# A change to a kernel

A Trainium2 kernel in raw Bass. Each change is traced through the code before it is run; then its result is given, and at the end why.

## The inputs

The reference program's inputs, by name, type and shape:

~~~text
L0_attn_a_resid: float32 [4, 1024, 256]
L0_attn_a_norm_w: float32 [256]
L0_attn_a_skip_w: float32 [512, 256]
L0_attn_a_in_w: float32 [512, 256]
L0_attn_a_conv_w: float32 [512, 4]
L0_attn_a_conv_b: float32 [512]
L0_attn_a_wd1: float32 [128, 512]
L0_attn_a_wd2: float32 [512, 128]
L0_attn_a_wd2_b: float32 [512]
L0_attn_a_wB: float32 [16, 512]
L0_attn_a_wC: float32 [16, 512]
L0_attn_a_A_log: float32 [512, 16]
L0_attn_a_W_D: float32 [512]
L0_attn_a_out_w: float32 [256, 512]
L0_attn_b_Wq: float32 [256, 256]
L0_attn_b_Wk: float32 [256, 256]
L0_attn_b_Wv: float32 [256, 256]
L0_attn_b_Wu: float32 [256, 256]
L0_attn_b_Wo: float32 [256, 256]
L0_ffn_W_q: float32 [256, 128]
L0_ffn_keys: float32 [2, 64, 64]
L0_ffn_down_embed: float32 [512, 256]
L0_ffn_up_embed: float32 [512, 256]
L0_ffn_gate_w: float32 [256, 1024]
L0_ffn_up_w: float32 [256, 1024]
L0_ffn_down_w: float32 [1024, 256]
~~~

## The kernel

This version passes the check below. Parts that the changes do not touch are left out, as marked.

~~~python
from contextlib import ExitStack
import numpy as np
import concourse.bass as bass
from concourse import mybir
FP32 = mybir.dt.float32
FP32R = mybir.dt.float32r
BF16 = mybir.dt.bfloat16
ALU = mybir.AluOpType
ACT = mybir.ActivationFunctionType
AX = mybir.AxisListType
P = 128
BATCH, SEQ, D = 4, 1024, 256
TOKENS = BATCH * SEQ
CHUNK = 512
CHUNKS = TOKENS // CHUNK
TILES = CHUNK // P
KD = D // P
E, N, R, TAPS = 512, 16, 128, 4
KE = E // P
EPS = 1e-5
EXP_LN_SET = "natural_log_exp_and_others"
def need(eng, sem, value):
    if isinstance(value, int) and value <= 0:
        return
    eng.wait_ge(sem, value)
class Chain:
    def __init__(self, eng, sem):
        self.eng, self.sem, self.base, self.k = eng, sem, 0, 0
    def link(self, ins):
        self.k += 1
        ins.then_inc(self.sem, 1)
        self.eng.wait_ge(self.sem, self.base + self.k)
# ... lines 33 to 38 left out
def in_time(ap):
    return ap.rearrange("x (b p h) -> x b h p", b=2, h=2)
PASSES = 2
PE_E = KE // PASSES
UNITS = PASSES * N
ALL_UNITS = CHUNKS * UNITS
def mamba(nc, res, dram):
    U_RING, C_RING, A_RING = 6, 8, 3
    ctx = ExitStack()
    with ctx:
        def sb(name, shape, dt=FP32):
            return ctx.enter_context(nc.sbuf_tensor("m_" + name, shape, dt))
        def sem(name):
            return ctx.enter_context(nc.semaphore("m_" + name))
        def ps(name, shape):
            return ctx.enter_context(nc.psum_tensor("m_" + name, shape, FP32))
        inw = sb("inw", [P, KD, E])
        skw = sb("skw", [P, KD, E])
        wd1 = sb("wd1", [P, KE, R])
        wd2 = sb("wd2", [P, E])
        wbc = sb("wbc", [P, KE, P])
        outw = sb("outw", [P, KE, D])
        normw = sb("normw", [P, KD])
        convw = sb("convw", [P, KE, TAPS])
# ... lines 63 to 68 stand in the diff
        pick = sb("pick", [P, 2 * N], FP32R)
        mhalf = sb("mhalf", [P, 2, TILES])
        nothing = sb("nothing", [P, KE, TAPS - 1])
        pause = sb("pause", [P, 2])
        stats = sb("stats", [P, TILES, 6])
        mv = sb("mv", [P, TILES, 2])
        sc = sb("sc", [P, 7, TILES])
# ... lines 76 to 140 stand in the diff
            b, i = PLACE[name, k]
            eng.wait_ge(full[b], i + 1)
        def wait_freed(eng, name, k):
            b, i = PLACE[name, k]
            eng.wait_ge(free[b], i + 1)
        def free_of(name, k):
            return free[PLACE[name, k][0]]
        def place(M):
            c, i = divmod(M, UNITS)
            return c, c % 2, i // N, i % N
        def pair(p):
            return slice(PE_E * p, PE_E * (p + 1))
        block = ctx.enter_context(nc.Block())
        @block.sync
        def _(sp):
            x_v = dram["x"].rearrange("b (s p h) d -> p (b s) (h d)", p=P, h=2)
            res_v = res[:, :, :].rearrange("p (s h) d -> p s (h d)", h=2)
            sp.dma_start(res_v[:, 0:2, :], x_v[:, 0:2, :]).then_inc(x_first, 16)
            sp.dma_start(normw[:, :], dram["norm_w"]).then_inc(w_in, 16)
            sp.dma_start(inw[:, :, :], dram["in_w"]).then_inc(w_in, 16)
            sp.dma_start(convw[:, :, :], dram["conv_w"]).then_inc(w_conv, 16)
# ... lines 162 to 176 stand in the diff
            def factors(k):
                pool.wait_ge(stats_ready, k + 1)
                need(pool, x_ready, k)
                pool.tensor_scalar(sc[:, 0, :], mv[:, :, 1], EPS, None, ALU.add)
                own.link(pool.tensor_scalar(sc[:, 1, :], mv[:, :, 1], 1.0 + EPS, EPS * EPS, ALU.mult, ALU.add))
                own.link(pool.tensor_tensor(sc[:, 2:4, :], sc[:, 0:2, :], mhalf[:, :, :], ALU.pow))
                pool.tensor_scalar(sc[:, 4, :], sc[:, 2, :], 1.0, None, ALU.add)
                own.link(pool.tensor_tensor(sc[:, 5:7, :], sc[:, 2:4, :],
                                            mv[:, :, 0].unsqueeze(1).to_broadcast([P, 2, TILES]), ALU.mult))
                pool.tensor_scalar(sc[:, 5:7, :], sc[:, 5:7, :], -1.0, None, ALU.mult).then_inc(factors_ready, 1)
            def times_x(k, e):
# ... lines 188 to 198 stand in the diff
            own.link(pool.memset(ident[:, :], 0.0))
            own.link(pool.affine_select(out=ident[:, :], in_=ident[:, :], compare_op=ALU.not_equal, fill=1.0,
                                        base=0, pattern=[[-1, P]], channel_multiplier=1))
            for row in (0, 64):
                own.link(pool.affine_select(out=pick32[:, :], in_=pick32[:, :], compare_op=ALU.not_equal, fill=1.0,
# ... lines 204 to 209 stand in the diff
            for M in range(ALL_UNITS):
                c, q, p, n = place(M)
                u = U[:, M % U_RING, :, :]
                pool.wait_ge(scan_done, PE_E * (M + 1))
# ... lines 214 to 228 stand in the diff
        def _(pe):
            def take(name, k):
                b, i = PLACE[name, k]
                need(pe, free[b], i)
# ... lines 233 to 276 stand in the diff
                    wait_freed(pe, "bc", c)
# ... lines 278 to 327 stand in the diff
            def part(name, k):
                q = k % 2
                if name == "norm":
                    act.wait_ge(factors_ready, k + 1)
                    for j in range(TILES):
                        last = nc.scalar.activation(rn[:, j, :], res[:, TILES * k + j, :], ACT.Identity,
                                                    bias=sc[:, 6, j:j + 1], scale=sc[:, 3, j:j + 1])
                    last.then_inc(rn_ready, 1)
                elif name == "double":
                    act.wait_ge(factors_ready, k + 1)
                    for j in range(TILES):
                        x = res[:, TILES * k + j, :]
                        last = nc.scalar.activation(x, x, ACT.Identity, bias=sc[:, 5, j:j + 1],
                                                    scale=sc[:, 4, j:j + 1])
                    last.then_inc(x_ready, 1)
                elif name[:4] == "turn":
                    d = int(name[4])
                    if d == 1:
                        edge = nothing[:, :, :]
# ... lines 347 to 367 stand in the diff
                    nc.scalar.activation(rT[:, :], bank(name, k), ACT.Copy).then_inc(free_of(name, k), 1)
# ... lines 369 to 390 stand in the diff
                c, q, p, n = place(s // PE_E)
                e = PE_E * p + s % PE_E
                if n == 0:
                    wait_freed(act, f"dt{e}", c)
# ... lines 395 to 445 stand in the diff
            def part(name, k):
                q = k % 2
                if name == "stats":
                    need(dve, factors_ready, k)
                    for j in range(TILES):
                        last = nc.vector.bn_stats(stats[:, j, :], res[:, TILES * k + j, :])
                    own.link(last)
# ... lines 453 to 488 stand in the diff
                    x = res[:, :, :].rearrange("p (s h) d -> p s (h d)", h=2)[:, 2 * k + int(name[3]), :]
                    nc.vector.tensor_tensor(x, x, bank(name, k), ALU.add).then_inc(free_of(name, k), 1)
            def mult(M):
                c, q, p, n = place(M)
                if n == 0:
                    dve.wait_ge(dx_ready, KE * c + PE_E * (p + 1))
                dve.wait_ge(B_full, M + 1)
                need(dve, nsum_done, M - U_RING + 1)
                nc.vector.tensor_tensor(U[:, M % U_RING, :, :], dx[:, q, pair(p), :],
                                        psB[:, :].unsqueeze(1).to_broadcast([P, PE_E, CHUNK]),
                                        ALU.mult).then_inc(mult_done, 1)
            def scan(M, j):
                c, q, p, n = place(M)
                s, e = PE_E * M + j, PE_E * p + j
                u = U[:, M % U_RING, j, :]
                if j == 0:
                    dve.wait_ge(mult_done, M + 1)
                    if q == 1 and n == 0:
                        dve.wait_ge(carry_ready, UNITS * (c // 2) + N * (p + 1))
                dve.wait_ge(dA_ready, s + 1)
                nc.vector.tensor_tensor_scan(u, dA[:, s % A_RING, :], u, carry[:, e, n:n + 1] if q else 0.0,
# ... lines 510 to 518 stand in the diff
                part(name, 0)
            mult(0)
            for M in range(ALL_UNITS):
                if M + 1 < ALL_UNITS:
# ... lines 523 to 536 stand in the diff
KM = (HIDDEN + EXPERTS) // P
KH = HIDDEN // P
ROWS = TOP * KEYS
assert ROWS == EXPERTS
UPPER = 2 * HIDDEN + EXPERTS
WEIGHTS = KD * UPPER + KM * D
PIECES = 4
FP32R = mybir.dt.float32r
class Shared:
    def __init__(self, sb):
        self.keyz = sb("keyz", [P, 2, 2, KEYS])
        self.weights = [sb(f"weights_{part}", [P, PIECES, WEIGHTS // PIECES], FP32R) for part in ("hi", "lo")]
        self.wq = sb("wq", [P, KD, P])
        self.ident = sb("ident", [P, P])
# ... lines 551 to 557 left out
        last = nc.vector.bn_stats(stats[:, j, :], res[:, TILES * c + j, :])
# ... lines 559 to 561 left out
        last = nc.vector.bn_aggr(mv4[:, j, :], stats[:, j, :])
    own.link(last)
    return nc.vector.tensor_copy(norms.mv[:, :, :].rearrange("p (c j) v -> p c j v", j=TILES)[:, c, :, :], mv4[:, :, :])
def ffn(nc, res, dram, name, shared, norms, first, out=None):
    ctx = ExitStack()
    with ctx:
        def sb(what, shape, dt=FP32):
            return ctx.enter_context(nc.sbuf_tensor(f"{name}_{what}", shape, dt))
        z = [sb("z_hi", [P, KD, CHUNK], FP32R), sb("z_lo", [P, KD, CHUNK], FP32R)]
        QT = sb("QT", [P, CHUNKS, CHUNK])
        ffn_queries(nc, res, dram, name + "q", shared, norms, first, z, QT)
        ffn_layers(nc, res, name + "l", shared, norms, first, z, QT, out)
def ffn_queries(nc, res, dram, name, shared, norms, first, z, QT):
    ctx = ExitStack()
    with ctx:
        def sb(what, shape, dt=FP32):
            return ctx.enter_context(nc.sbuf_tensor(f"{name}_{what}", shape, dt))
        def sem(what):
            return ctx.enter_context(nc.semaphore(f"{name}_{what}"))
        def ps(what, shape):
            return ctx.enter_context(nc.psum_tensor(f"{name}_{what}", shape, FP32))
        keyz, weights, wq, ident = shared.keyz, shared.weights, shared.wq, shared.ident
        whole = sb("whole", [P, PIECES, WEIGHTS // PIECES]) if first else None
        mhalf = sb("mhalf", [P, TILES])
        pause = sb("pause", [P, 2])
        stats = sb("stats", [P, TILES, 6])
        mv4 = sb("mv4", [P, TILES, 2])
# ... lines 589 to 595 stand in the diff
        hi_ready, z_high, z_low = sem("hi_ready"), sem("z_high"), sem("z_low")
        dve_own, pool_own = sem("dve_own"), sem("pool_own")
        def low(eng, i):
            eng.wait_ge(hi_ready, i + 1)
            eng.tensor_tensor(weights[1][:, i, :], whole[:, i, :], weights[0][:, i, :].bitcast(FP32), ALU.subtract)
        block = ctx.enter_context(nc.Block())
        @block.sync
        def _(sp):
            if first:
                sp.dma_start(wq[:, :, :], dram["W_q"]).then_inc(w_q, 16)
                for i in range(PIECES):
                    sp.dma_start(whole[:, i, :], dram["ffn_w"][:, i, :]).then_inc(w_piece[i], 16)
                sp.wait_ge(keyz_clear, 1)
                sp.dma_start(keyz[0:64, :, 0, :], dram["keys"]).then_inc(w_keys, 16)
                sp.dma_start(keyz[64:128, :, 1, :], dram["keys"]).then_inc(w_keys, 16)
                sp.wait_ge(w_keys, 32)
        @block.gpsimd
        def _(pool):
# ... lines 614 to 620 left out
            pool.memset(pause[:, 1:2], 0.0).then_inc(const_ready, 1)
            pool.wait_ge(const_ready, 1)
            for c in range(CHUNKS):
                at = slice(TILES * c, TILES * (c + 1))
                pool.wait_ge(var_ready, c + 1 if first else 1)
                pool.tensor_tensor(norms.inv[:, at, 0], norms.var[:, at], mhalf[:, :], ALU.pow).then_inc(inv_ready, 1)
# ... lines 627 to 629 left out
        def _(pe):
            pe.wait_ge(const_ready, 1)
# ... lines 632 to 644 left out
            if first:
                pe.wait_ge(w_q, 16)
# ... lines 647 to 656 left out
        def _(act):
            def fetch(c, q):
                act.wait_ge(turn_full, c + 1)
                nc.scalar.activation(zT[:, q, :, :], psT[:, q, :, :], ACT.Copy).then_inc(zT_ready, 1)
            def keep_queries(c, q):
                act.wait_ge(q_full, c + 1)
                nc.scalar.activation(in_time(QT[:, c, :]), psQ[:, q, :].rearrange("x (b h p) -> x b h p", b=2, h=2),
                                     ACT.Copy).then_inc(QT_ready, 1)
            def high(i):
                nc.scalar.activation(weights[0][:, i, :], whole[:, i, :], ACT.Copy).then_inc(hi_ready, 1)
            fetch(0, 0)
            nc.scalar.activation(z[0][:, :, :], psT[:, 0, :, :], ACT.Copy).then_inc(z_high, 1)
# ... lines 669 to 673 left out
            for i in range(PIECES):
# ... lines 675 to 677 left out
                if first:
                    act.wait_ge(w_piece[i], 16)
# ... lines 680 to 682 left out
        def _(dve):
            own = Chain(dve, dve_own)
            def statistics(c):
                own.link(token_statistics(nc, own, norms, res, stats, mv4, pause, c))
                per_chunk = norms.var[:, :].rearrange("p (c j) -> p c j", j=TILES)
                nc.vector.tensor_scalar(per_chunk[:, c, :], mv4[:, :, 1], EPS, None, ALU.add).then_inc(var_ready, 1)
# ... lines 689 to 700 left out
            else:
                nc.vector.tensor_scalar(norms.var[:, :], norms.mv[:, :, 1], EPS, None, ALU.add).then_inc(var_ready, 1)
# ... lines 703 to 724 left out
def ffn_layers(nc, res, name, shared, norms, first, z, QT, out):
    ctx = ExitStack()
    with ctx:
        def sb(what, shape, dt=FP32):
            return ctx.enter_context(nc.sbuf_tensor(f"{name}_{what}", shape, dt))
        def sem(what):
            return ctx.enter_context(nc.semaphore(f"{name}_{what}"))
        def ps(what, shape):
            return ctx.enter_context(nc.psum_tensor(f"{name}_{what}", shape, FP32))
        keyz, weights, ident = shared.keyz, shared.weights, shared.ident
        pause = sb("pause", [P, 5])
        stats = sb("stats", [P, TILES, 6])
# ... lines 737 to 746 left out
        W = sb("W", [P, TILES, TOP, KEYS])
# ... lines 748 to 754 left out
        dif_ready, exp_ready, ex_ready, SW_ready, C_ready = (sem(s) for s in ("dif_ready", "exp_ready", "ex_ready",
# ... lines 756 to 765 left out
        if out is not None:
            @block.sync
            def _(sp):
                out_v = out.rearrange("b (s p h) d -> p (b s) (h d)", p=P, h=2)
                res_v = res[:, :, :].rearrange("p (s h) d -> p s (h d)", h=2)
                for c in range(CHUNKS):
                    sp.wait_ge(out_free, 2 * c + 4)
                    sp.dma_start(out_v[:, 2 * c:2 * c + 2, :], res_v[:, 2 * c:2 * c + 2, :]).then_inc(stored, 16)
# ... lines 774 to 787 left out
        def _(pe):
            C = W[:, :, :, :].rearrange("p j a b -> p j (a b)")
# ... lines 790 to 851 left out
        def _(act):
            pairs = QT[:, :, :].rearrange("x (t s) (u w) -> x t (s u) w", t=2, u=2)
# ... lines 854 to 884 left out
        def _(dve):
# ... lines 886 to 901 left out
            def highest(c):
# ... lines 903 to 915 left out
                for t, (at, n) in enumerate(((0, TOP), (TOP, KEYS))):
                    part = ex[:, :, at:at + n].rearrange("p (b h) k -> p b h k", b=2)
# ... lines 918 to 946 left out
            def low(c, i):
# ... lines 948 to 980 left out
SEQ_TILES = SEQ // P
Q_SCALE = 0.25
def attention(nc, res, dram, norms):
    ctx = ExitStack()
    with ctx:
        def sb(what, shape, dt=FP32):
            return ctx.enter_context(nc.sbuf_tensor("a_" + what, shape, dt))
        def sem(what):
            return ctx.enter_context(nc.semaphore("a_" + what))
        def ps(what, shape):
            return ctx.enter_context(nc.psum_tensor("a_" + what, shape, FP32))
        whole = sb("whole", [P, KD, 4 * D])
        w = [sb("w_hi", [P, KD, 4 * D], FP32R), sb("w_lo", [P, KD, 4 * D], FP32R)]
        KV_COLUMNS, Q_COLUMNS, U_COLUMNS = 0, 2 * D, 3 * D
        wo = sb("wo", [P, KD, D])
        ident = sb("ident", [P, P])
# ... lines 997 to 999 left out
        stats = sb("stats", [P, TILES, 6])
# ... lines 1001 to 1014 left out
        ou = ps("ou", [P, TILES, 2 * D])
        w_whole, w_high, w_low, w_o, const_ready = (sem(s) for s in ("w_whole", "w_high", "w_low", "w_o", "const_ready"))
# ... lines 1017 to 1036 left out
        def _(pool):
# ... lines 1038 to 1048 left out
            def inverse_norms(b):
                for h in range(HALVES):
                    pool.wait_ge(ssq_ready, HALVES * b + h + 1)
                    at = slice(TILES * h, TILES * (h + 1))
                    pool.tensor_tensor(rinv[:, at, :], ssq[:, at, :], mhalf[:, :, :], ALU.pow).then_inc(rinv_ready, 1)
            pool.wait_ge(var_ready, 1)
            for n in range(BATCH):
                at = slice(SEQ_TILES * n, SEQ_TILES * (n + 1))
# ... lines 1057 to 1061 left out
        def _(pe):
# ... lines 1063 to 1101 left out
            def queries(first):
                for half in range(HALVES):
                    for g in range(KD):
                        i = KD * half + g
                        pe.wait_ge(ring_free, first + i - 1)
                        at = Q_COLUMNS + g * P
# ... lines 1108 to 1162 left out
        def _(act):
# ... lines 1164 to 1173 left out
            def queries(first):
                for half in range(HALVES):
                    for g in range(KD):
                        i = KD * half + g
                        act.wait_ge(ring_full, first + i + 1)
                        nc.scalar.activation(qT[:, g, half * CHUNK:(half + 1) * CHUNK], ring[:, i % 2, :], ACT.Relu,
                                             scale=Q_SCALE).then_inc(ring_free, 1)
# ... lines 1181 to 1293 left out
        def sb(name, shape, dt=FP32):
            return ctx.enter_context(nc.sbuf_tensor(name, shape, dt))
# ... lines 1296 to 1333 left out
    arrays, dram = {}, {}
    for name, w in laid.items():
        arrays["in_" + name] = np.ascontiguousarray(w)
        dram[name] = nc.dram_tensor("in_" + name, w.shape, FP32, kind="ExternalInput").ap()
# ... lines 1338 to 1341 left out
~~~

## The check

Each version is built for the chip and then run in the instruction-level simulator with its race detector on. The run must end, and the outputs must be finite and agree with the reference within bounds. A version can fail by a data race, a semaphore race, a deadlock, NaN or inf, wrong values, a read of memory that it has not written, or a refusal by the build. The simulator fills memory that was never written with NaN and refuses most reads of bytes that still belong to an earlier tile.

## Change 1, to the kernel above

~~~diff
--- before.py
+++ after.py
@@ -63,6 +63,8 @@
         convb = sb("convb", [P, KE])
         wd2b = sb("wd2b", [P, KE])
         wskip = sb("wskip", [P, KE])
+        taps = sb("taps", [P, KE, TAPS, P])
+        skip = sb("skip", [P, KE, P])
         negA = sb("negA", [P, KE, N])
         ident = sb("ident", [P, P])
         pick32 = sb("pick32", [P, 2 * N])
@@ -76,65 +78,70 @@
         rn = sb("rn", [P, TILES, D])
         rnT = sb("rnT", [P, KD, CHUNK])
         xin = sb("xin", [P, KE, TAPS - 1 + CHUNK])
-        work = sb("work", [P, KE, CHUNK])
+        work = sb("work", [P, 2, CHUNK])
         rT = sb("rT", [P, CHUNK])
         xs = sb("xs", [P, 2, KE, CHUNK])
-        gate = sb("gate", [P, 2, KE, CHUNK])
+        gate = sb("gate", [P, 2, TILES, E])
+        gated = sb("gated", [P, KE, CHUNK])
         delta = sb("delta", [P, 2, KE, CHUNK])
         dx = sb("dx", [P, 2, KE, CHUNK])
         stack = sb("stack", [P, 2, CHUNK], FP32R)
         U = sb("U", [P, U_RING, PE_E, CHUNK])
         C = sb("C", [P, C_RING, CHUNK])
+        rows = sb("rows", [2 * N, CHUNK])
+        c_rows = nc.dram_tensor("c_rows", (2, N, CHUNK), FP32, kind="Internal").ap()
         carry = sb("carry", [P, KE, N])
-        y = ps("y", [P, PE_E, CHUNK])
-        psB, psC, job = ps("psB", [P, CHUNK]), ps("psC", [P, CHUNK]), ps("job", [P, CHUNK])
+        y = ps("y", [P, TILES, PE_E * P])
+        psB, job = ps("psB", [P, CHUNK]), ps("job", [P, 2, CHUNK])
         dA = ps("dA", [P, A_RING, CHUNK])
         x_first, x_rest = sem("x_first"), sem("x_rest")
-        w_in, w_conv, w_d, w_bc, w_out, w_A = (sem(s) for s in ("w_in", "w_conv", "w_d", "w_bc", "w_out", "w_A"))
+        w_in, w_conv, w_mid, w_out = (sem(s) for s in ("w_in", "w_conv", "w_mid", "w_out"))
         const_ready, pick_ready = sem("const_ready"), sem("pick_ready")
         stats_ready, factors_ready, rn_ready, x_ready = (sem(s) for s in ("stats_ready", "factors_ready", "rn_ready",
                                                                           "x_ready"))
-        conv_in, xs_ready = sem("conv_in"), sem("xs_ready")
+        taps_ready, xs_ready = sem("taps_ready"), sem("xs_ready")
         high_ready, ln_ready, dx_ready = sem("high_ready"), sem("ln_ready"), sem("dx_ready")
-        B_full, C_full, C_ready = sem("B_full"), sem("C_full"), sem("C_ready")
+        B_full, rows_ready, rows_out = sem("B_full"), sem("rows_ready"), sem("rows_out")
+        C_ready = [sem(f"C_ready{i}") for i in range(C_RING)]
         dA_ready, mult_done, scan_done = sem("dA_ready"), sem("mult_done"), sem("scan_done")
         carry_ready, hc_ready, nsum_done = sem("carry_ready"), sem("hc_ready"), sem("nsum_done")
-        gate_ready, gate_done, y_read = sem("gate_ready"), sem("gate_done"), sem("y_read")
+        gate_ready, gate_done = sem("gate_ready"), sem("gate_done")
         dve_own, act_own, pool_own = sem("dve_own"), sem("act_own"), sem("pool_own")
-        banks = [job[:, :], y[:, 0, :], y[:, 1, :]]
-        full = [sem(f"bank{i}_full") for i in range(3)]
-        free = [sem(f"bank{i}_free") for i in range(3)]
-        HEAD_JOBS = ("turn0", "turn1", "in0", "in1", "in2", "in3", "low", "bc", "dt0", "dt1", "dt2", "dt3",
-                     "sk0", "sk1", "sk2", "sk3")
-        PE_AT = {0: "turn0", 1: "turn1", 2: "in0", 4: "in1", 6: "in2", 8: "in3", 10: "out0", 12: "out1",
-                 14: "sk0", 15: "sk1", 16: "sk2", 17: "sk3", 20: "low", 21: "bc", 23: "dt0", 25: "dt1", 27: "dt2",
-                 29: "dt3"}
-        ACT_AT = {0: "turn0", 1: "turn1", 2: "in0", 4: "in1", 6: "in2", 8: "in3", 14: "sk0", 15: "sk1", 16: "sk2",
-                  17: "sk3", 18: "silu", 20: "low", 21: "bc", 22: "norm", 24: "double", 23: "dt0", 25: "dt1",
-                  27: "dt2", 29: "dt3"}
-        DVE_AT = {2: "gated1", 3: "in0", 5: "in1", 7: "in2", 9: "in3", 11: "out0", 13: "out1", 15: "stats",
-                  18: "gated0", 22: "bc", 24: "dt0", 26: "dt1", 28: "dt2", 30: "dt3"}
-        POOL_AT = {3: "gate1", 16: "factors", 19: "gate0", 25: "dx0", 27: "dx1", 29: "dx2", 31: "dx3"}
-        def part_of(at, M):
+        halves = y[:, :, :].rearrange("p (a t) e -> p a (t e)", a=2)
+        banks = [job[:, 0, :], job[:, 1, :], halves[:, 0, :], halves[:, 1, :]]
+        full = [sem(f"bank{i}_full") for i in range(4)]
+        free = [sem(f"bank{i}_free") for i in range(4)]
+        HEAD_JOBS = ("turn0", "turn1", "in0", "in1", "cv0", "in2", "cv1", "in3", "cv2", "cv3", "low", "bc",
+                     "dt0", "dt1", "dt2", "dt3", "sk0", "sk1", "sk2", "sk3")
+        TAIL_JOBS = ("back2", "back3", "out0", "out1")
+        PE_AT = {0: ("turn0", "turn1"), 1: ("in0",), 2: ("cv0",), 3: ("cv0+",), 4: ("in1", "back2"),
+                 5: ("cv1", "back3"), 6: ("cv1+",), 7: ("in2",), 8: ("cv2",), 9: ("cv2+",), 10: ("in3",),
+                 11: ("cv3",), 12: ("cv3+",), 13: ("out0",), 14: ("out0+",), 15: ("low",), 16: ("low+",),
+                 17: ("bc",), 18: ("bc+",), 19: ("dt0",), 20: ("dt1",), 21: ("dt2",), 22: ("dt3",),
+                 23: ("out1",), 24: ("out1+",), 25: ("sk0",), 26: ("sk1",), 27: ("sk2",), 28: ("sk3",),
+                 29: ("back0",), 30: ("back1",)}
+        ACT_AT = {0: ("turn0", "turn1"), 1: ("in0",), 3: ("cv0",), 4: ("in1", "back2"), 5: ("back3",), 6: ("cv1",),
+                  7: ("in2",), 9: ("cv2",), 10: ("in3",), 12: ("cv3",), 13: ("silu",), 16: ("low",), 18: ("bc",),
+                  19: ("dt0",), 20: ("dt1",), 21: ("dt2",), 22: ("dt3",), 23: ("norm",), 24: ("double",),
+                  25: ("sk0",), 26: ("sk1",), 27: ("sk2",), 28: ("sk3",), 29: ("back0",), 30: ("back1",)}
+        DVE_AT = {2: ("gate1",), 14: ("stats",), 15: ("out0",), 18: ("gate0",), 19: ("bc",), 20: ("dt0",),
+                  21: ("dt1",), 22: ("dt2",), 23: ("dt3",), 25: ("out1",)}
+        POOL_AT = {15: ("factors",), 21: ("dx0",), 22: ("dx1",), 23: ("dx2",), 24: ("dx3",)}
+        BEHIND = {"out0": -1, "out0+": -1, "out1": -1, "out1+": -1, "gate1": -1, "back2": -1, "back3": -1,
+                  "gate0": 0, "back0": 0, "back1": 0, "silu": 0, "stats": 2, "factors": 2, "norm": 2, "double": 2}
+        def parts_of(at, M):
             c, i = divmod(M, UNITS)
-            name = at.get(i)
-            if name is None:
-                return None
-            k = c + {"out": -1, "gated1": -1, "gate1": -1, "gated0": 0, "gate0": 0, "stats": 2, "factors": 2,
-                     "norm": 2, "double": 2}.get("out" if name[:3] == "out" else name, 1)
-            return (name, k) if 0 <= k < CHUNKS else None
-        PLACE, taken = {}, [0, 0, 0]
+            chunks = [(name, c + BEHIND.get(name, 1)) for name in at.get(i, ())]
+            return [(name, k) for name, k in chunks if 0 <= k < CHUNKS]
+        PLACE, taken = {}, [0, 0, 0, 0]
         for i, name in enumerate(HEAD_JOBS):
-            PLACE[name, 0] = i % 3, taken[i % 3]
-            taken[i % 3] += 1
+            PLACE[name, 0] = i % 4, taken[i % 4]
+            taken[i % 4] += 1
         HEAD_TAKEN = tuple(taken)
-        for M in range(ALL_UNITS):
-            if part_of(PE_AT, M):
-                PLACE[part_of(PE_AT, M)] = 0, taken[0]
-                taken[0] += 1
-        for i in range(2):
-            PLACE[f"out{i}", CHUNKS - 1] = i, taken[i]
-            taken[i] += 1
+        main = [job for M in range(ALL_UNITS) for job in parts_of(PE_AT, M) if job[0][-1] != "+"]
+        for i, which in enumerate(main + [(name, CHUNKS - 1) for name in TAIL_JOBS]):
+            PLACE[which] = i % 2, taken[i % 2]
+            taken[i % 2] += 1
         def bank(name, k):
             return banks[PLACE[name, k][0]]
         def wait_full(eng, name, k):
@@ -162,15 +169,24 @@
             sp.dma_start(convb[:, :], dram["conv_b"]).then_inc(w_conv, 16)
             sp.dma_start(wd2b[:, :], dram["wd2_b"]).then_inc(w_conv, 16)
             sp.dma_start(wskip[:, :], dram["W_D"]).then_inc(w_conv, 16)
-            sp.dma_start(wd1[:, :, :], dram["wd1"]).then_inc(w_d, 16)
-            sp.dma_start(wd2[:, :], dram["wd2"]).then_inc(w_d, 16)
+            sp.dma_start(wd1[:, :, :], dram["wd1"]).then_inc(w_mid, 16)
+            sp.dma_start(wd2[:, :], dram["wd2"]).then_inc(w_mid, 16)
             for k in range(4):
-                sp.dma_start(wbc[:, :, 32 * k:32 * k + N], dram["wB"]).then_inc(w_bc, 16)
-                sp.dma_start(wbc[:, :, 32 * k + N:32 * k + 2 * N], dram["wC"]).then_inc(w_bc, 16)
-            sp.dma_start(negA[:, :, :], dram["A_log"]).then_inc(w_A, 16)
+                sp.dma_start(wbc[:, :, 32 * k:32 * k + N], dram["wB"]).then_inc(w_mid, 16)
+                sp.dma_start(wbc[:, :, 32 * k + N:32 * k + 2 * N], dram["wC"]).then_inc(w_mid, 16)
+            sp.dma_start(negA[:, :, :], dram["A_log"]).then_inc(w_mid, 16)
             sp.dma_start(skw[:, :, :], dram["skip_w"]).then_inc(w_out, 16)
             sp.dma_start(res_v[:, 2:, :], x_v[:, 2:, :]).then_inc(x_rest, 16)
             sp.dma_start(outw[:, :, :], dram["out_w"]).then_inc(w_out, 16)
+            for M in range(ALL_UNITS):
+                c, q, p, n = place(M)
+                if M % UNITS == 0:
+                    sp.wait_ge(rows_ready, c + 1)
+                    sp.dma_start(c_rows[q, :, :], rows[N:, :]).then_inc(rows_out, 16)
+                    sp.wait_ge(rows_out, 16 * (c + 1))
+                need(sp, hc_ready, M - C_RING + 1)
+                sp.dma_start(C[:, M % C_RING, :],
+                             c_rows[q, n:n + 1, :].to_broadcast([P, CHUNK])).then_inc(C_ready[M % C_RING], 16)
         @block.gpsimd
         def _(pool):
             own = Chain(pool, pool_own)
@@ -188,11 +204,6 @@
                 wait_freed(pool, f"dt{e}", k)
                 pool.tensor_tensor(dx[:, k % 2, e, :], delta[:, k % 2, e, :], xs[:, k % 2, e, :],
                                    ALU.mult).then_inc(dx_ready, 1)
-            def gate_mult(k, p):
-                pool.wait_ge(y_read, PASSES * k + p + 1)
-                pool.wait_ge(gate_ready, k + 1)
-                g = gate[:, k % 2, pair(p), :]
-                pool.tensor_tensor(g, g, xs[:, k % 2, pair(p), :], ALU.mult).then_inc(gate_done, 1)
             pool.memset(mhalf[:, :, :], -0.5)
             pool.memset(nothing[:, :, :], 0.0)
             pool.memset(pick32[:, :], 0.0)
@@ -204,6 +215,14 @@
                                             base=-row, pattern=[[-1, 2 * N]], channel_multiplier=1))
             pool.memset(pause[:, 1:2], 0.0).then_inc(const_ready, 1)
             factors(0)
+            pool.wait_ge(w_conv, 64)
+            pool.wait_ge(const_ready, 1)
+            for e in range(KE):
+                last = pool.tensor_tensor(taps[:, e, :, :], ident[:, :].unsqueeze(1).to_broadcast([P, TAPS, P]),
+                                          convw[:, e, :].unsqueeze(2).to_broadcast([P, TAPS, P]), ALU.mult)
+                last.then_inc(taps_ready, 1)
+            pool.tensor_tensor(skip[:, :, :], ident[:, :].unsqueeze(1).to_broadcast([P, KE, P]),
+                               wskip[:, :].unsqueeze(2).to_broadcast([P, KE, P]), ALU.mult).then_inc(taps_ready, 1)
             factors(1)
             for e in range(KE):
                 times_x(0, e)
@@ -214,15 +233,12 @@
                 if q == 0:
                     pool.tensor_copy(carry[:, pair(p), n], u[:, :, CHUNK - 1]).then_inc(carry_ready, 1)
                     pool.wait_ge(carry_ready, UNITS * (c // 2) + N * p + n + 1)
-                pool.wait_ge(C_ready, M + 1)
+                pool.wait_ge(C_ready[M % C_RING], 16 * (M // C_RING + 1))
                 pool.tensor_tensor(u, u, C[:, M % C_RING, :].unsqueeze(1).to_broadcast([P, PE_E, CHUNK]),
                                    ALU.mult).then_inc(hc_ready, 1)
-                if part_of(POOL_AT, M):
-                    name, k = part_of(POOL_AT, M)
+                for name, k in parts_of(POOL_AT, M):
                     if name == "factors":
                         factors(k)
-                    elif name[:4] == "gate":
-                        gate_mult(k, int(name[4]))
                     elif name[:2] == "dx":
                         times_x(k, int(name[2]))
         @block.tensor
@@ -233,44 +249,70 @@
                 return banks[b]
             def done(name, k, last):
                 last.then_inc(full[PLACE[name, k][0]], 1)
-            def mm(out, pairs):
+            def mm(out, pairs, first=True, last=True):
                 for k, (w, x) in enumerate(pairs):
-                    last = nc.tensor.matmul(out, w, x, start=k == 0, stop=k == len(pairs) - 1)
-                return last
-            def part(name, k):
-                q = k % 2
+                    ins = nc.tensor.matmul(out, w, x, start=first and k == 0, stop=last and k == len(pairs) - 1)
+                return ins
+            def part(name, k, whole=False):
+                q, more = k % 2, name[-1] == "+"
+                if more:
+                    name = name[:-1]
+                    out = bank(name, k)
                 if name[:4] == "turn":
                     d = int(name[4])
                     pe.wait_ge(rn_ready, k + 1)
                     out = take(name, k)
                     for j in range(TILES):
                         last = nc.tensor.transpose(out[:, j * P:(j + 1) * P], rn[:, j, d * P:(d + 1) * P], ident[:, :])
-                elif name[:2] in ("in", "sk"):
-                    e, w = int(name[2]) * P, inw if name[:2] == "in" else skw
-                    if name[2] == "0":
+                elif name[:2] == "in":
+                    e = int(name[2]) * P
+                    if e == 0:
                         wait_freed(pe, "turn0", k)
                         wait_freed(pe, "turn1", k)
-                    out = take(name, k)
-                    last = mm(out, [(w[:, d, e:e + P], rnT[:, d, :]) for d in range(KD)])
-                elif name == "low":
-                    pe.wait_ge(xs_ready, k + 1)
-                    last = mm(take(name, k), [(wd1[:, e, :], xs[:, q, e, :]) for e in range(KE)])
-                elif name == "bc":
-                    last = mm(take(name, k), [(wbc[:, e, :], xs[:, q, e, :]) for e in range(KE)])
+                    last = mm(take(name, k), [(inw[:, d, e:e + P], rnT[:, d, :]) for d in range(KD)])
+                elif name[:2] == "sk":
+                    t = int(name[2]) * P
+                    last = mm(take(name, k), [(rnT[:, d, t:t + P], skw[:, d, :]) for d in range(KD)])
+                elif name[:2] == "cv":
+                    e = int(name[2])
+                    if not more:
+                        pe.wait_ge(taps_ready, e + 1)
+                        wait_freed(pe, f"in{e}", k)
+                        out = take(name, k)
+                    last = mm(out, [(taps[:, e, t, :], xin[:, e, t:t + CHUNK])
+                                    for t in (range(TAPS) if whole else (2, 3) if more else (0, 1))],
+                              not more, more or whole)
+                elif name in ("low", "bc"):
+                    w = wd1 if name == "low" else wbc
+                    if not more:
+                        pe.wait_ge(xs_ready, k + 1)
+                        out = take(name, k)
+                    last = mm(out, [(w[:, e, :], xs[:, q, e, :])
+                                    for e in (range(KE) if whole else (2, 3) if more else (0, 1))],
+                              not more, more or whole)
                 elif name[:2] == "dt":
                     e = int(name[2]) * P
                     if e == 0:
                         wait_freed(pe, "low", k)
                     last = mm(take(name, k), [(wd2[:, e:e + P], rT[:, :])])
+                elif name[:4] == "back":
+                    e = int(name[4])
+                    pe.wait_ge(gate_done, PASSES * k + e // PE_E + 1)
+                    out = take(name, k)
+                    for t in range(TILES):
+                        last = nc.tensor.transpose(out[:, t * P:(t + 1) * P], gate[:, q, t, e * P:(e + 1) * P],
+                                                   ident[:, :])
                 elif name[:3] == "out":
                     i = int(name[3])
-                    pe.wait_ge(gate_done, PASSES * (k + 1))
-                    out = take(name, k)
-                    for h in range(2):
-                        for e in range(KE):
-                            last = nc.tensor.matmul(out[:, h * D:(h + 1) * D], in_time(gate[:, q, e, :])[:, i, h, :],
-                                                    outw[:, e, :], start=e == 0, stop=e == KE - 1)
-                done(name, k, last)
+                    if not more:
+                        if i == 0:
+                            wait_freed(pe, "back3", k)
+                        out = take(name, k)
+                    for h in (range(2) if whole else (1,) if more else (0,)):
+                        last = mm(out[:, h * D:(h + 1) * D], [(in_time(gated[:, e, :])[:, i, h, :], outw[:, e, :])
+                                                              for e in range(KE)])
+                if more or whole or name[:2] not in ("cv", "lo", "bc", "ou"):
+                    last.then_inc(full[PLACE[name, k][0]], 1)
             def spread_B(M):
                 c, q, p, n = place(M)
                 if M % UNITS == 0:
@@ -278,50 +320,47 @@
                 need(pe, mult_done, M)
                 nc.tensor.matmul(psB[:, :], pick[:, n:n + 1].to_broadcast([P, P]), stack[:, q, :], start=True,
                                  stop=True).then_inc(B_full, 1)
-            def spread_C(M):
-                c, q, p, n = place(M)
-                if M % UNITS == 0:
-                    wait_freed(pe, "bc", c)
-                need(pe, C_ready, M)
-                nc.tensor.matmul(psC[:, :], pick[:, N + n:N + n + 1].to_broadcast([P, P]), stack[:, q, :], start=True,
-                                 stop=True).then_inc(C_full, 1)
             def nsum(M):
                 c, q, p, n = place(M)
                 if n == 0:
-                    need(pe, y_read, M // N)
+                    need(pe, gate_done, M // N)
+                    for t in range(TILES):
+                        for j in range(PE_E):
+                            e = PE_E * p + j
+                            nc.tensor.matmul(y[:, t, j * P:(j + 1) * P], xs[:, q, e, t * P:(t + 1) * P], skip[:, e, :],
+                                             start=t % 2 == 0 and j == 0, stop=False, skip_group_check=True)
                 pe.wait_ge(hc_ready, M + 1)
-                for e in range(PE_E):
-                    last = nc.tensor.matmul(y[:, e, :], ident[:, :], U[:, M % U_RING, e, :], start=n == 0,
-                                            stop=n == N - 1)
+                for t in range(TILES):
+                    for j in range(PE_E):
+                        last = nc.tensor.matmul(y[:, t, j * P:(j + 1) * P], U[:, M % U_RING, j, t * P:(t + 1) * P],
+                                                ident[:, :], start=False, stop=n == N - 1, is_transpose=True,
+                                                skip_group_check=True)
                 last.then_inc(nsum_done, 1)
             pe.wait_ge(const_ready, 1)
             pe.wait_ge(w_in, 32)
             for name in HEAD_JOBS:
                 if name == "low":
-                    pe.wait_ge(w_d, 32)
-                    pe.wait_ge(w_bc, 128)
+                    pe.wait_ge(w_mid, 176)
                 if name == "sk0":
                     pe.wait_ge(pick_ready, 1)
                     spread_B(0)
-                    spread_C(0)
                     pe.wait_ge(w_out, 32)
-                part(name, 0)
-            spread_C(1)
+                part(name, 0, True)
             spread_B(1)
-            for b in (1, 2):
+            pe.wait_ge(taps_ready, KE + 1)
+            for b in (2, 3):
                 pe.wait_ge(free[b], HEAD_TAKEN[b])
             for M in range(ALL_UNITS):
                 if M + 2 < ALL_UNITS:
                     spread_B(M + 2)
-                    spread_C(M + 2)
-                if part_of(PE_AT, M):
-                    part(*part_of(PE_AT, M))
+                for name, k in parts_of(PE_AT, M):
+                    part(name, k)
                 if M >= 2:
                     nsum(M - 2)
             nsum(ALL_UNITS - 2)
             nsum(ALL_UNITS - 1)
-            part("out0", CHUNKS - 1)
-            part("out1", CHUNKS - 1)
+            for name in TAIL_JOBS:
+                part(name, CHUNKS - 1, True)
         @block.scalar
         def _(act):
             own = Chain(act, act_own)
@@ -347,21 +386,28 @@
                         if q:
                             edge = xin[:, :, CHUNK:]
                         if k > 0:
-                            wait_freed(act, "in3", k - 1)
+                            wait_full(act, "cv3", k - 1)
                         nc.scalar.activation(xin[:, :, 0:TAPS - 1], edge, ACT.Copy)
                     wait_full(act, name, k)
                     nc.scalar.activation(in_time(rnT[:, d, :]),
                                          bank(name, k).rearrange("x (b h p) -> x b h p", b=2, h=2), ACT.Copy,
                                          scale=normw[:, d:d + 1]).then_inc(free_of(name, k), 1)
                 elif name[:2] == "in":
-                    e, ps = int(name[2]), bank(name, k)
                     wait_full(act, name, k)
-                    nc.scalar.activation(xin[:, e, TAPS - 1:], ps, ACT.Copy)
-                    nc.scalar.activation(ps, ps, ACT.Identity, bias=convb[:, e:e + 1],
-                                         scale=convw[:, e, TAPS - 1:TAPS]).then_inc(conv_in, 1)
+                    nc.scalar.activation(xin[:, int(name[2]), TAPS - 1:], bank(name, k),
+                                         ACT.Copy).then_inc(free_of(name, k), 1)
+                elif name[:2] == "cv":
+                    e = int(name[2])
+                    wait_full(act, name, k)
+                    nc.scalar.activation(xs[:, q, e, :], bank(name, k), ACT.Identity,
+                                         bias=convb[:, e:e + 1]).then_inc(free_of(name, k), 1)
                 elif name[:2] == "sk":
                     wait_full(act, name, k)
                     nc.scalar.activation(gate[:, q, int(name[2]), :], bank(name, k),
+                                         ACT.Copy).then_inc(free_of(name, k), 1)
+                elif name[:4] == "back":
+                    wait_full(act, name, k)
+                    nc.scalar.activation(gated[:, int(name[4]), :], bank(name, k),
                                          ACT.Copy).then_inc(free_of(name, k), 1)
                 elif name == "low":
                     wait_full(act, name, k)
@@ -369,22 +415,27 @@
                 elif name == "bc":
                     wait_full(act, name, k)
                     nc.scalar.activation(stack[:, q, :], bank(name, k), ACT.Copy).then_inc(high_ready, 1)
+                    need(act, rows_out, 16 * k)
+                    nc.scalar.activation(rows[:, :], bank(name, k)[0:2 * N, :], ACT.Copy).then_inc(rows_ready, 1)
                 elif name[:2] == "dt":
                     e, ps = int(name[2]), bank(name, k)
-                    w = work[:, e, :]
+                    w = work[:, e % 2, :]
                     wait_full(act, name, k)
+                    if e >= 2:
+                        wait_freed(act, f"dt{e - 2}", k)
                     last = nc.scalar.activation(w, ps, ACT.Abs, bias=wd2b[:, e:e + 1])
                     nc.scalar.activation(ps, ps, ACT.Relu, bias=wd2b[:, e:e + 1])
                     own.link(last)
                     own.link(nc.scalar.activation(w, w, ACT.Exp, scale=-1.0))
                     nc.scalar.activation(w, w, ACT.Ln, bias=1.0).then_inc(ln_ready, 1)
             def silu_x(k):
-                wait_freed(act, "in3", k)
+                for e in range(KE):
+                    wait_freed(act, f"cv{e}", k)
                 x = xs[:, k % 2, :, :]
                 nc.scalar.activation(x, x, ACT.Silu).then_inc(xs_ready, 1)
             def silu_gate(k):
-                wait_freed(act, "sk2", k)
-                wait_freed(act, "sk3", k)
+                for t in range(TILES):
+                    wait_freed(act, f"sk{t}", k)
                 g = gate[:, k % 2, :, :]
                 nc.scalar.activation(g, g, ACT.Silu).then_inc(gate_ready, 1)
             def decay(s):
@@ -395,51 +446,43 @@
                 need(act, scan_done, s - A_RING + 1)
                 nc.scalar.activation(dA[:, s % A_RING, :], delta[:, q, e, :], ACT.Exp,
                                      scale=negA[:, e, n:n + 1]).then_inc(dA_ready, 1)
-            def keep_C(M):
-                act.wait_ge(C_full, M + 1)
-                need(act, hc_ready, M - C_RING + 1)
-                nc.scalar.activation(C[:, M % C_RING, :], psC[:, :], ACT.Copy).then_inc(C_ready, 1)
             act.wait_ge(const_ready, 1)
             nc.scalar.activation(pick[:, :], pick32[:, :], ACT.Copy).then_inc(pick_ready, 1)
             part("norm", 0)
             act.wait_ge(w_in, 32)
             act.wait_ge(w_conv, 64)
-            for name in ("turn0", "turn1", "in0", "in1", "in2", "in3"):
+            for name in ("turn0", "turn1", "in0", "in1", "cv0", "in2", "cv1", "in3", "cv2", "cv3"):
                 part(name, 0)
             part("double", 0)
             silu_x(0)
             nc.scalar.preload_act_table_set(EXP_LN_SET)
-            act.wait_ge(w_A, 16)
+            act.wait_ge(w_mid, 176)
             own.link(nc.scalar.activation(negA[:, :, :], negA[:, :, :], ACT.Exp))
             own.link(nc.scalar.activation(negA[:, :, :], negA[:, :, :], ACT.Copy, scale=-1.0))
             for name in ("low", "bc", "dt0", "dt1", "dt2", "dt3"):
                 part(name, 0)
             for s in range(PE_E):
                 decay(s)
-            keep_C(0)
             for name in ("sk0", "sk1", "sk2", "sk3"):
                 part(name, 0)
-            keep_C(1)
             act.wait_ge(x_rest, 16)
             part("norm", 1)
             part("double", 1)
             for M in range(ALL_UNITS):
                 if M + 1 < ALL_UNITS:
                     decay(PE_E * (M + 1))
-                if M + 2 < ALL_UNITS:
-                    keep_C(M + 2)
-                late = part_of(ACT_AT, M) and part_of(ACT_AT, M)[0] == "silu"
-                if part_of(ACT_AT, M) and not late:
-                    part(*part_of(ACT_AT, M))
                 if M + 1 < ALL_UNITS:
                     decay(PE_E * (M + 1) + 1)
-                if late:
-                    k = part_of(ACT_AT, M)[1]
-                    silu_x(k)
-                    if k == 1:
-                        silu_gate(0)
-                    silu_gate(k)
-                    nc.scalar.preload_act_table_set(EXP_LN_SET)
+                for name, k in parts_of(ACT_AT, M):
+                    if name == "silu":
+                        if k + 1 < CHUNKS:
+                            silu_x(k + 1)
+                        silu_gate(k)
+                        nc.scalar.preload_act_table_set(EXP_LN_SET)
+                    else:
+                        part(name, k)
+            for name in ("back2", "back3"):
+                part(name, CHUNKS - 1)
         @block.vector
         def _(dve):
             own = Chain(dve, dve_own)
@@ -453,36 +496,24 @@
                     for j in range(TILES):
                         last = nc.vector.bn_aggr(mv[:, j, :], stats[:, j, :])
                     last.then_inc(stats_ready, 1)
-                elif name[:2] == "in":
-                    e, ps = int(name[2]), bank(name, k)
-                    dve.wait_ge(conv_in, KE * k + e + 1)
-                    if k >= 2:
-                        dve.wait_ge(gate_done, PASSES * (k - 2) + e // PE_E + 1)
-                    for t in range(TAPS - 2):
-                        own.link(nc.vector.scalar_tensor_tensor(ps, xin[:, e, t:t + CHUNK], convw[:, e, t:t + 1], ps,
-                                                                ALU.mult, ALU.add))
-                    t = TAPS - 2
-                    nc.vector.scalar_tensor_tensor(xs[:, q, e, :], xin[:, e, t:t + CHUNK], convw[:, e, t:t + 1], ps,
-                                                   ALU.mult, ALU.add).then_inc(free_of(name, k), 1)
                 elif name == "bc":
                     dve.wait_ge(high_ready, k + 1)
                     low = stack[64:, q, :]
                     last = nc.vector.tensor_tensor(low, bank(name, k)[64:, :], low.bitcast(FP32), ALU.subtract)
                     own.link(last)
+                    dve.wait_ge(rows_ready, k + 1)
                     nc.vector.memset(pause[:, 0:1], 0.0).then_inc(free_of(name, k), 1)
                 elif name[:2] == "dt":
                     e = int(name[2])
                     dve.wait_ge(ln_ready, KE * k + e + 1)
-                    nc.vector.tensor_tensor(delta[:, q, e, :], bank(name, k), work[:, e, :],
+                    nc.vector.tensor_tensor(delta[:, q, e, :], bank(name, k), work[:, e % 2, :],
                                             ALU.add).then_inc(free_of(name, k), 1)
-                elif name[:5] == "gated":
-                    p = int(name[5])
+                elif name[:4] == "gate":
+                    p = int(name[4])
                     dve.wait_ge(nsum_done, UNITS * k + N * (p + 1))
-                    for e in range(PE_E):
-                        x = xs[:, q, PE_E * p + e, :]
-                        last = nc.vector.scalar_tensor_tensor(x, x, wskip[:, PE_E * p + e:PE_E * p + e + 1],
-                                                              y[:, e, :], ALU.mult, ALU.add)
-                    last.then_inc(y_read, 1)
+                    dve.wait_ge(gate_ready, k + 1)
+                    g = gate[:, q, :, PE_E * P * p:PE_E * P * (p + 1)]
+                    nc.vector.tensor_tensor(g, g, y[:, :, :], ALU.mult).then_inc(gate_done, 1)
                 elif name[:3] == "out":
                     wait_full(dve, name, k)
                     dve.wait_ge(x_ready, k + 1)
@@ -510,9 +541,6 @@
                                              ALU.mult, ALU.add).then_inc(scan_done, 1)
             dve.wait_ge(x_first, 16)
             part("stats", 0)
-            dve.wait_ge(w_conv, 64)
-            for name in ("in0", "in1", "in2", "in3"):
-                part(name, 0)
             dve.wait_ge(x_rest, 16)
             part("stats", 1)
             for name in ("bc", "dt0", "dt1", "dt2", "dt3"):
@@ -523,14 +551,9 @@
                     mult(M + 1)
                 for j in range(PE_E):
                     scan(M, j)
-                if part_of(DVE_AT, M):
-                    part(*part_of(DVE_AT, M))
-            part("gated1", CHUNKS - 1)
-            dve.wait_ge(y_read, PASSES * CHUNKS)
-            dve.wait_ge(gate_done, PASSES * CHUNKS - 1)
-            dve.wait_ge(gate_ready, CHUNKS)
-            g = gate[:, 1, pair(1), :]
-            nc.vector.tensor_tensor(g, g, xs[:, 1, pair(1), :], ALU.mult).then_inc(gate_done, 1)
+                for name, k in parts_of(DVE_AT, M):
+                    part(name, k)
+            part("gate1", CHUNKS - 1)
             part("out0", CHUNKS - 1)
             part("out1", CHUNKS - 1)
 HIDDEN, KEYS, EXPERTS, TOP = 1024, 64, 512, 8
@@ -589,7 +612,8 @@
         zn = sb("zn", [P, 2, TILES, D])
         zT = sb("zT", [P, 2, KD, CHUNK])
         psT, psQ = ps("psT", [P, 2, KD, CHUNK]), ps("psQ", [P, 2, CHUNK])
-        w_q, w_keys, w_piece = sem("w_q"), sem("w_keys"), [sem(f"w_piece{i}") for i in range(PIECES)]
+        w_q, w_keys = sem("w_q"), sem("w_keys")
+        w_piece = [sem(f"w_piece{i}") for i in range(PIECES)] if first else []
         const_ready, keyz_clear = sem("const_ready"), sem("keyz_clear")
         var_ready, inv_ready, zn_ready = sem("var_ready"), sem("inv_ready"), sem("zn_ready")
         turn_full, zT_ready, q_full, QT_ready = sem("turn_full"), sem("zT_ready"), sem("q_full"), sem("QT_ready")
~~~

### Trace

1. Hunks in order.
- Buffers: `taps`, `skip`, `gated`, `rows` and DRAM `c_rows` are new; `work` is halved; `gate` is token-major; `y` is [P,4,256]; `psC` is gone; `job` has two banks.
- Semaphores: `w_mid`, `taps_ready`, `rows_ready`, `rows_out` and eight `C_ready` replace others; `full`/`free` become four.
- Tables: tuples per unit, "+" halves, `TAIL_JOBS`; main jobs alternate over banks 0 and 1.
- SP: round trip of C rows and broadcast loads. Pool: diagonal matrices, no gate multiply.
- PE: convolution by `taps`, token-major skip gate, `back` transposes, transposing `nsum`. ACT: cv, back, rows; `keep_C` goes. DVE: convolution goes; gate multiplies with `y`.
- `ffn_queries`: `w_piece` exists only if `first`.

2. Space. PSUM: `y` 4 x 256 x 4 = 4096 B, two banks; `psB` 1, `job` 2, `dA` 3: eight exactly. SBUF bytes per partition: inw, skw, outw 12288; wd1, wd2, wbc 6144; small constants and statistics 1472; rn and rnT 8192; xin 8240; work 4096; rT 2048; xs, gate, delta, dx 65536; gated 8192; stack 4096; U 24576; C 16384; rows 2048; carry 256; taps 8192; skip 2048. The sum is 173808. `res` at 32 x 256 x 4 adds 32768: 206576. The Trainium skill gives about 208 KiB usable, so about 6,200 B remain. The allocations around `mamba` are left out; the shared FFN weights cannot be live, since 65536 B more would have overfilled the passing version too.

3. Head banks. Twenty jobs over four banks, five each. cv0 takes bank 0 after turn0; cv1 takes bank 2 after in0; low bank 2, bc bank 3, dt0 to dt3 banks 0 to 3, sk0 to sk3 banks 0 to 3. Can the head lock? Pool makes all taps before `factors(1)`, which needs `x_ready` from ACT's `double`; ACT reaches that after cv3, which needs only taps. dt3 needs bc freed; DVE's bc waits `rows_ready` 1, and ACT's first `need(act, rows_out, 0)` is empty. No cycle. PE then holds `nsum` until `free[2]` and `free[3]` reach 5, so `y` is not overwritten while a head job lives there.

4. Taps operands: Pool waits `w_conv` 64 (four loads) and `const_ready`; `ident` is chained through `own.link`. PE waits `taps_ready` e+1 per cv, and 5 before the first `skip` use. All SBUF operands, legal on Pool.

5. Main bank cycle for a middle chunk, order of takes: turn0, turn1, in0, cv0, in1, back2, cv1, back3, in2, cv2, in3, cv3, out0, low, bc, dt0 to dt3, out1, sk0 to sk3, back0, back1. Each take needs the job two earlier to be freed.
- cv1 at 5 needs in1, freed by ACT at 4; back3 needs back2, also ACT 4; in2 at 7 needs cv1, ACT 6.
- bc at 17 needs out0, DVE 15; dt1 at 20 needs bc, DVE 19; dt2 at 21 needs dt0, DVE 20; out1 at 23 needs dt2, DVE 22; sk1 at 26 needs out1, DVE 25.
Does DVE at unit 20 need PE at 21? It needs `mult(21)`, whose B comes from PE iteration 19, and `nsum_done` 16, from iteration 17. ACT's decay at M needs `scan_done` 2M+1, which needs DVE unit M only. Every wait points backwards.

6. Gate handshake. `nsum(16)` runs in PE iteration 18 and waits `gate_done` 1. DVE's gate0 stands at 18 and needs `nsum_done` 16 (iteration 17), `gate_ready` 1 (ACT 13) and `mult(19)` (B at iteration 17). `nsum(32)` at 34 needs 2, given by DVE at 34 after `nsum(31)` at 33. Last chunk: `part("gate1", CHUNKS - 1)` gives 16, which PE's tail back2 awaits; ACT has its own tail back2 and back3. This closes.

7. `y` flags. The `first_mm` matmul at t=0, j=0 clears a bank for t=0,1; t=2, j=0 clears the second. Later skip matmuls find clear bits and overwrite, disjoint columns; they set the bits. Then 16 units add `U` slices by `is_transpose=True, start=False`. Does a transpose add? The Trainium skill's PSUM page says the transpose that never accumulates is one of 1- or 2-byte elements; `U` and `ident` are FP32, and an fp32 transpose sets bits like a matmul. That supports accumulation without stating it outright. Operand order (data stationary, identity moving) agrees with `out = in.T @ identity`, and layout gives tokens on partitions, channel j in columns. This is the riskiest point.

8. C route. SP stores `rows[N:, :]`, partitions 16 to 31, which are the C columns of `wbc`; waits `rows_out` 16(c+1) before any load. M=0..7 load freely; M=8 needs `hc_ready` 1. Each slot's semaphore has one load in flight, and Pool waits 16 x (M//8 + 1): M=255 gives 512. At chunk c+2 the rewrite of `c_rows[q]` follows loads consumed long before. ACT overwrites `rows` only after `rows_out` 16k.

9. bc sharing: after `high_ready`, DVE reads bank partitions 64 up while ACT reads 0 to 31. A PSUM collision? Same bank, different quadrants; the same page says those run clean. The bank is freed only after DVE waits `rows_ready`, so PE cannot overwrite ACT's read.

10. Buffer reuse. `work` e%2: ACT waits dt{e-2} freed. `gate[q]` is rewritten by sk at 25 after ACT consumed back3 of k-2 at 5. `gated` is rewritten at 29, once back0 is full, behind out1+ at 24 on PE, whose matmuls complete in order. `xs[q]` is written at 3 behind a cv full that follows the old skip matmuls. `xin` edges wait cv3 full of k-1; cv waits in{e} freed. `rnT` is replaced after ACT waited sk full.

11. Removed waits: `conv_in`, `y_read`, `C_full` go with their users. silu at 13 produces xs c+1 before low at 15; at c=7 only the gate is done. In `ffn_queries`, `w_piece` is used under `if first:` where printed.

12. Forecast: no fault is found. The riskiest access is the fp32 transpose adding into `y` with `start=False`, supported by the skip matmuls that set the bits first and by the 4-byte dtype. A wrong-value result there is the main residual; tight SBUF space is second.

Verdict before the run: it passes the check (chance of passing: 70 in 100).

### Result

The version passed the check. It also gave the right result on a Trainium2 chip.

## Why change 1 passed

A near version deadlocked:

~~~text
DeadlockException: Deadlock detected!
simulate(): machine quiescent with 5 timeline(s) still parked — deadlock:
  Core 0: PE waits for DVE, DVE waits for PE.
  The program has branches, so an instruction said to be still to come may never run.
  Core 0: PE is stuck at I-5797 (EventSemaphore, just before kernel.py:254): m_bank1_free (Sem145) is 97 and must be >= 98. DVE I-9983 (TensorTensor, kernel.py:519) would add 1, but comes 3 instructions after I-9979, where DVE is stuck.
[cut]
~~~

From that version to this one:

~~~diff
--- before.py
+++ after.py
@@ -96,5 +96,5 @@
         dA = ps("dA", [P, A_RING, CHUNK])
         x_first, x_rest = sem("x_first"), sem("x_rest")
-        w_in, w_conv, w_mid, w_out, w_A = (sem(s) for s in ("w_in", "w_conv", "w_mid", "w_out", "w_A"))
+        w_in, w_conv, w_mid, w_out = (sem(s) for s in ("w_in", "w_conv", "w_mid", "w_out"))
         const_ready, pick_ready = sem("const_ready"), sem("pick_ready")
         stats_ready, factors_ready, rn_ready, x_ready = (sem(s) for s in ("stats_ready", "factors_ready", "rn_ready",
@@ -175,5 +175,5 @@
                 sp.dma_start(wbc[:, :, 32 * k:32 * k + N], dram["wB"]).then_inc(w_mid, 16)
                 sp.dma_start(wbc[:, :, 32 * k + N:32 * k + 2 * N], dram["wC"]).then_inc(w_mid, 16)
-            sp.dma_start(negA[:, :, :], dram["A_log"]).then_inc(w_A, 16)
+            sp.dma_start(negA[:, :, :], dram["A_log"]).then_inc(w_mid, 16)
             sp.dma_start(skw[:, :, :], dram["skip_w"]).then_inc(w_out, 16)
             sp.dma_start(res_v[:, 2:, :], x_v[:, 2:, :]).then_inc(x_rest, 16)
@@ -341,5 +341,5 @@
             for name in HEAD_JOBS:
                 if name == "low":
-                    pe.wait_ge(w_mid, 160)
+                    pe.wait_ge(w_mid, 176)
                 if name == "sk0":
                     pe.wait_ge(pick_ready, 1)
@@ -457,5 +457,5 @@
             silu_x(0)
             nc.scalar.preload_act_table_set(EXP_LN_SET)
-            act.wait_ge(w_A, 16)
+            act.wait_ge(w_mid, 176)
             own.link(nc.scalar.activation(negA[:, :, :], negA[:, :, :], ACT.Exp))
             own.link(nc.scalar.activation(negA[:, :, :], negA[:, :, :], ACT.Copy, scale=-1.0))
@@ -482,4 +482,6 @@
                     else:
                         part(name, k)
+            for name in ("back2", "back3"):
+                part(name, CHUNKS - 1)
         @block.vector
         def _(dve):
@@ -611,5 +613,6 @@
         zT = sb("zT", [P, 2, KD, CHUNK])
         psT, psQ = ps("psT", [P, 2, KD, CHUNK]), ps("psQ", [P, 2, CHUNK])
-        w_q, w_keys, w_piece = sem("w_q"), sem("w_keys"), [sem(f"w_piece{i}") for i in range(PIECES)]
+        w_q, w_keys = sem("w_q"), sem("w_keys")
+        w_piece = [sem(f"w_piece{i}") for i in range(PIECES)] if first else []
         const_ready, keyz_clear = sem("const_ready"), sem("keyz_clear")
         var_ready, inv_ready, zn_ready = sem("var_ready"), sem("inv_ready"), sem("zn_ready")
~~~

The place most likely to break is the last chunk's tail. `TAIL_JOBS` makes PE issue back2, back3, out0 and out1 for chunk 7. PE's out0 begins with `wait_freed(pe, "back3", k)`, and only ACT's `back` branch adds that increment. ACT's unit loop reaches back2 and back3 only up to chunk 6, so the closing `for name in ("back2", "back3"): part(name, CHUNKS - 1)` supplies the last two.

The count ties the message to this line. Banks 0 and 1 each take 5 head jobs and 92 of the 184 main jobs, 97 in all. Tail back3 is index 97 on bank 1, so out0 waits for 98. The near version lacks the ACT loop and stopped at exactly 97, needing 98.

The message names a DVE TensorTensor as the increment still to come. That is likely the residual add of out1, the next release of bank 1. DVE is likely parked on out0's full wait, whose increment PE never reaches. The true missing party is ACT, which the printed part of the message does not name.

Rule, from the code: every bank job taken by PE needs one consumer that frees it. The folding of `w_A` into `w_mid` and the conditional `w_piece` do not touch this count.

The trace in hindsight. Step 6 decided it: it pairs PE's tail back2 with "ACT has its own tail back2 and back3", the line whose absence deadlocked the near version. It did not count bank 1 to 98. The recount agrees: 173808 B and 206576 B, five head jobs per bank, `gate_done` 16, `C_ready` 512. Step 2 rested on left-out allocations; the successful build settles that doubt. Step 7's doubt, whether an fp32 transpose with `start=False` adds into `y`, is settled for this kernel by the simulator's values and separately by the right result on the chip.

To carry over. When a change adds bank jobs to a producer's tail after the unit loop, check that each consumer engine has matching tail calls, and count the bank's free increments up to the last wait.
